# A change to a kernel

A Trainium2 kernel in raw Bass. Each change is traced through the code before it is run; then its result is given, and at the end why.

## The inputs

From the reference program:

~~~python
kernel_name = 'mk_flamingo_gated_d4_seqx_r8_8a6472'
~~~

The reference program's inputs, by name, type and shape:

~~~text
x: float32 [4, 512, 128]
ctx_1024: float32 [4, 77, 128]
mask_BxSxS2_bk0: bool [4, 512, 77]
mask_Bx1x1xS2_bf1: bool [4, 1, 1, 77]
g_xattn: float32 [4]
g_ffn: float32 [4]
L0_xattn_Wq: float32 [128, 128]
L0_xattn_bq: float32 [128]
L0_xattn_Wk: float32 [128, 128]
L0_xattn_bk: float32 [128]
L0_xattn_Wv: float32 [128, 128]
L0_xattn_bv: float32 [128]
L0_xattn_Wo: float32 [128, 128]
L0_xattn_bo: float32 [128]
L0_ffn_router_w: float32 [128, 8]
L0_ffn_router_b: float32 [8]
L0_ffn_expert_w: float32 [8, 128, 128]
L0_ffn_expert_b: float32 [8, 128]
L1_xattn_Wq: float32 [128, 128]
L1_xattn_Wk: float32 [128, 128]
L1_xattn_Wv: float32 [128, 128]
L1_xattn_gq: float32 [128]
L1_xattn_bq: float32 [128]
L1_xattn_gk: float32 [128]
L1_xattn_bk: float32 [128]
L1_xattn_gv: float32 [128]
L1_xattn_bv: float32 [128]
L1_ffn_gate_w: float32 [8, 128]
L1_ffn_wg: float32 [8, 512, 128]
L1_ffn_bg: float32 [8, 512]
L1_ffn_wi: float32 [8, 512, 128]
L1_ffn_bi: float32 [8, 512]
L1_ffn_wo: float32 [8, 128, 512]
L1_ffn_bo: float32 [8, 128]
L2_xattn_Wq: float32 [128, 1024]
L2_xattn_bq: float32 [1024]
L2_xattn_Wk: float32 [128, 1024]
L2_xattn_bk: float32 [1024]
L2_xattn_Wv: float32 [128, 1024]
L2_xattn_bv: float32 [1024]
L2_xattn_Wo: float32 [1024, 128]
L2_xattn_bo: float32 [128]
L2_ffn_g1: float32 [128]
L2_ffn_Wq: float32 [128, 128]
L2_ffn_Wdkv: float32 [128, 64]
L2_ffn_Wuk: float32 [64, 128]
L2_ffn_Wuv: float32 [64, 128]
L2_ffn_Wo: float32 [128, 128]
L2_ffn_g2: float32 [128]
L2_ffn_gate_w: float32 [128, 8]
L2_ffn_w1: float32 [8, 128, 256]
L2_ffn_w2: float32 [8, 256, 128]
L3_xattn_w_q: float32 [128, 128]
L3_xattn_b_q: float32 [128]
L3_xattn_w_k: float32 [128, 128]
L3_xattn_b_k: float32 [128]
L3_xattn_w_v: float32 [128, 128]
L3_xattn_b_v: float32 [128]
L3_xattn_w_o: float32 [128, 128]
L3_xattn_b_o: float32 [128]
L3_ffn_Wp1: float32 [128, 128]
L3_ffn_bp1: float32 [128]
L3_ffn_Wp2: float32 [128, 8]
L3_ffn_bp2: float32 [8]
L3_ffn_W1: float32 [8, 128, 256]
L3_ffn_b1: float32 [8, 256]
L3_ffn_W2: float32 [8, 256, 128]
L3_ffn_b2: float32 [8, 128]
L3_ffn_Wo: float32 [128, 128]
L3_ffn_bo: float32 [128]
~~~

## The kernel

This version passes the check below. Parts that the changes do not touch are left out, as marked.

~~~python
import numpy as np
import concourse.bass as bass
from concourse import mybir
from contextlib import ExitStack
F32 = mybir.dt.float32
BF16 = mybir.dt.bfloat16
F16 = mybir.dt.float16
I32 = mybir.dt.int32
U8 = mybir.dt.uint8
ALU = mybir.AluOpType
ACT = mybir.ActivationFunctionType
AX = mybir.AxisListType
B, S, D = 4, 512, 128
KEYS = 77
H, HD = 16, 8
HD2 = 64
# ... lines 17 to 19 left out
HK = H * KEYS
RG = 4
GK = H // RG * KEYS
CK = B * KEYS
NC = -(-HK // P)
LAST = HK - (NC - 1) * P
E = 8
HID1 = 512
HID2 = 256
J1, J2 = HID1 // P, HID2 // P
LAT = 64
VE = HD + 1
HALF = 4
PIECES = 3
BANK = 512
NEG = -3.0e38
SEL = HID2 + J2 + J2 * D + 1
TOP1, TOP2, TOP2N = 8, 19, 18
RANKS = 17
PLANS = 5
LN_EPS, RMS_EPS = 1e-5, 1e-6
K2 = 2
SLOTS = NT * P * K2 // P + E - 1
EXPERT = 2 * HID1 + 2 * J1 + HID1
# ... lines 44 to 49 left out
X0, F0, X1, F1, X2, MLA, MOE, X3, F3 = range(9)
KV1 = 2
ROUNDS = {X0: 1, F0: 1, X1: 2, F1: 1, X2: 1, MLA: 2, MOE: 1, X3: 1, F3: 1}
TURNED = {X0: 1, F0: 1, X1: 2, F1: 1, X2: 1, MLA: 1, MOE: 0, X3: 1, F3: 1}
# ... lines 54 to 57 left out
X_NEW = {X0: NT, F0: NT, X1: NT, F1: 2 * B, X2: NT, MLA: B, MOE: NT * E, X3: NT, F3: B}
XNEW0 = {s: 2 + sum(X_NEW[i] for i in range(s)) for s in range(10)}
LAYER = {X0: 0, X1: 1, X2: 2, X3: 3}
KV_PS0 = {X0: 0, X1: 1, X2: 2, X3: 2 + H}
# ... lines 62 to 64 left out
E0_LINKS = NT * (HALF - 1)
WARM = {MLA: 8, F3: 6}
FOLDS = 3 * H
# ... lines 68 to 82 left out
VROW = H * 2 * VE
# ... lines 84 to 107 left out
class Tile:
# ... lines 109 to 112 left out
    def slot(self, m):
        return self.k % m
def skewed_loop(eng, steps, total, unroll):
    deep = max(lag for _, lag in steps)
    turns = (total - deep) // unroll
    t = 0
    while t < total + deep:
        if t == deep and turns > 1:
            with eng.Fori(0, turns) as g:
                for i in range(unroll):
                    for f, lag in steps:
                        f(Tile(g, unroll, t + i - lag))
            t += turns * unroll
        else:
            for f, lag in steps:
                if 0 <= t - lag < total:
# ... lines 129 to 137 left out
GROUPS = {
    "a": [("ident", P), ("hm", H), ("hg", H // RG), ("hk", len(HELD)), ("desc", E), ("gates", 8), ("ctxT", CK),
# ... lines 140 to 159 left out
def build(nc, x_in, packed, w_ffn1, w_moe, w_mla, split2, w_ffn3, rope, mask1, mask3, normed1, sums1, out):
    ctx = ExitStack()
    with ctx:
# ... lines 163 to 180 left out
        att = sb("att", [P, 4, HK])
        PT = sb("PT", [P, 2, NC, P])
# ... lines 183 to 197 left out
        mx = sb("mx", [P, 2, H])
        rs = sb("rs", [P, 2, H])
# ... lines 200 to 209 left out
        G = att[:, :, :].rearrange("p a n -> p (a n)")[:, 0:12 * NT * E].rearrange("p (k t e) -> p k t e", k=12, e=E)
# ... lines 211 to 245 left out
        chosen1 = att[:, :, :].rearrange("p a n -> p (a n)")[:, 12 * NT * E:12 * NT * E + 2 * EXPERT]\
# ... lines 247 to 269 left out
        ctx3 = att[:, 3, 0:B * 3 * KEYS].rearrange("p (b i k) -> p b i k", b=B, i=3)
        seen3 = C[:, 2048:2048 + B * 3 * KEYS].rearrange("p (b i k) -> p b i k", b=B, i=3)
        seen, hidden_keys = VBD[:, 0:CK], VBD[:, CK:2 * CK]
        per_batch = VBD[:, 2 * CK:2 * CK + 8 * B].rearrange("p (k b) -> p k b", b=B)
        even = VBD[:, 2 * CK + 8 * B:2 * CK + 8 * B + 32]
# ... lines 275 to 298 left out
        sel = att[:, 0:2, 0:SEL]
# ... lines 300 to 302 left out
        wide = PT[:, :, 0:E, :]
        hsum = PT[:, :, E, :]
        ps = ctx.enter_context(nc.psum_tensor("ps", [P, 8, BANK], F32))
# ... lines 306 to 324 left out
        fold_ps, fold_act, fold_dve = sem("fold_ps"), sem("fold_act"), sem("fold_dve")
        ctx_sb = sem("ctx_projected")
        staged, scores, scores_read, rowmax, shifted = map(sem, ("q_staged", "scores", "scores_read", "rowmax", "shifted"))
        expd, rowsum, recip, probs, probsT_ps, probsT, attn_out = map(
# ... lines 329 to 338 left out
        e0_ps, e0_scaled, e0_added, e0_pair, e0_half, dve_chain = map(
            sem, ("e0_ps", "e0_scaled", "e0_added", "e0_pair", "e0_half", "dve_chain"))
# ... lines 341 to 355 left out
        CREDITS = [(turned, B), (turned_sb, B), (q_ps, B - 1), (q_sb, B - 1), (up_ps, 2), (silu, 2), (down_ps, 4),
                   (x_new, 2), (scores, 2), (scores_read, 1), (shifted, 1), (expd, 2), (probs, 2), (probsT_ps, 6),
# ... lines 358 to 360 left out
        def wait(eng, sm, value):
            if isinstance(value, int) and value <= 0:
                return
            eng.wait_ge(sm, value)
# ... lines 365 to 373 left out
        def heads(a):
            return a.rearrange("p (h k) -> p h k", k=KEYS)
        def by_group(a):
            return a.rearrange("p (g h k) -> p g h k", g=RG, k=KEYS)
        def group_scores(s):
            if s == X2:
                return heads(flat[:, 0:HK])
            return ps[:, 0:RG, 0:GK].rearrange("p g (h k) -> p g h k", k=KEYS)
        def over_group_keys(a):
            return a.rearrange("p (g h) -> p g h", g=RG).unsqueeze(3).to_broadcast([P, RG, H // RG, KEYS])
        SPLIT = H - 6
        def over_keys(a):
            return a.unsqueeze(2).to_broadcast([P, H, KEYS])
        def over_part(a):
            return a.unsqueeze(2).to_broadcast([P, SPLIT, KEYS])
        def fold_of(u):
            if u < H:
                return u, 2
            pair, rest = divmod(u - H, 4)
            return 2 * pair + rest % 2, rest // 2
        def copied_by(u):
            return (fold_dve, u // 3 + 1) if u % 3 == 2 else (fold_act, u - u // 3 + 1)
        def folded(u):
            h, k = fold_of(u)
            return (KBD[:, :, :], C[:, :].rearrange("p (b n) -> p b n", b=B), VWT)[k][:, :, h * KEYS:(h + 1) * KEYS]
        def attended(s, t):
            return ps[:, 6 + t.slot(2), 0:D] if s == X2 else ps[:, 7, t.slot(2) * D:(t.slot(2) + 1) * D]
        def put(name, n):
            return NTH[name, n] + 1
        def read(name, n):
            return READS[name, n]
        def probabilities(n, g):
# ... lines 406 to 411 left out
        def _(sp):
# ... lines 413 to 434 left out
            for j, i in HELD:
                (first, rows), mine = PART[j], slice(i * HD, (i + 1) * HD)
# ... lines 437 to 450 left out
            sp.wait_ge(x_new, XNEW0[X2])
# ... lines 452 to 487 left out
        def _(pe):
# ... lines 489 to 529 left out
            def weighted_bias(n):
                pe.wait_ge(tables_set, 3)
                pe.wait_ge(wT_sb, n + 1)
                for b in range(B):
                    rows = slice(TB * E * b, TB * E * (b + 1))
# ... lines 535 to 539 left out
            def keys_values(s, part=None):
                if s in (X0, X3):
                    l = LAYER[s]
                    pe.wait_ge(*((ld["a"], 16) if s == X0 else (ld["e"], 32)))
                    if part != 2:
                        mm(ps[:, 0 if s == X0 else 2, 0:CK], w(f"{l}wk"), w("ctxT"), start=True, stop=True).then_inc(kv_ps, 1)
                    else:
                        pe.wait_ge(kv_sb, KV_SB0[s] + 1)
                        mm(ps[:, 2, 0:CK], w("rot"), k3_s, start=True, stop=True).then_inc(kv_ps, 1)
# ... lines 549 to 557 left out
                else:
                    pe.wait_ge(out_sb, SLOTS)
                    pe.wait_ge(wo_set, SLOTS)
                    for u in range(FOLDS):
# ... lines 562 to 569 left out
                        mm(ps[:, u % 6, 0:CK], lhs, (kT2, kT2, vT2)[k][c][rows, :], start=True, stop=True).then_inc(fold_ps, 1)
                    pe.wait_ge(fold_act, FOLDS - BY_DVE)
                    pe.wait_ge(fold_dve, BY_DVE)
# ... lines 573 to 581 left out
            def cross(s):
                n0 = tiles_before(s)
                def score(t):
                    pe.wait_ge(staged, t.n + 1)
                    pe.wait_ge(scores_read, t.n + n0 - NT + 1)
                    causal = s == X2 and t.k % TB == 0
                    if s == X2:
                        for c in range(3):
                            a, z = c * BANK, min((c + 1) * BANK, HK)
                            m = mm(flat[:, a:z], qs[:, t.slot(2), :], batch(KBD, t.group)[:, a:z],
                                   start=True, stop=not causal)
                            if causal:
                                m = mm(flat[:, a:z], identb[:, :], cmaskb[:, a:z], start=False, stop=True)
                    else:
                        for g in range(RG):
                            rows = slice(32 * g, 32 * g + 32)
                            m = mm(ps[:, g, 0:GK], qs[rows, t.slot(2), :], batch(KBG, t.group)[rows, :],
                                   start=True, stop=True)
                    m.then_inc(scores, 1)
                def turn_probs(t):
                    pe.wait_ge(probs, t.n + n0 + 3)
                    for k in range(3):
                        pe.wait_ge(probsT, t.n * 3 + 3 * n0 + k + 1)
                        for c in range(4 * k, min(4 * k + 4, NC)):
                            m = P if c < NC - 1 else LAST
                            q = pe.transpose(ps[0:m, (3 if s == X2 else 4) + k, (c % 4) * P:(c % 4 + 1) * P],
                                             att[:, 2 + t.slot(2), c * P:c * P + m], ident)
                        q.then_inc(probsT_ps, 1)
                def product(t):
                    pe.wait_ge(x_new, t.n + XNEW0[s] - (1 if s == X2 else 0))
                    for k in range(3):
                        pe.wait_ge(probsT, t.n * 3 + 3 * n0 + k + 4)
                        for c in range(4 * k, min(4 * k + 4, NC)):
                            m = P if c < NC - 1 else LAST
                            q = mm(attended(s, t), PT[0:m, t.slot(2), c, :],
                                   batch(VW, t.group)[0:m, c * D:(c + 1) * D], start=(c == 0), stop=(c == NC - 1))
                    q.then_inc(attn_out, 1)
                if s != X2:
                    pe.wait_ge(kbd, KEYED[s] + 1)
                if s == X2:
                    pe.wait_ge(vw_bo, 1)
                    pe.wait_ge(bf_done, 2)
                skewed_loop(pe, [(score, 0), (product, 3), (turn_probs, 2)], NT, TB if s == X2 else NT)
# ... lines 625 to 641 left out
            def headwise(s, wo):
                n0, m0 = tiles_before(s), HEADS0[s]
                def score(t):
                    pe.wait_ge(shifted, n0 + t + 1)
# ... lines 646 to 658 left out
                def turn_exp(t, parts):
                    pe.wait_ge(expd, n0 + t + 3)
# ... lines 661 to 669 left out
                def weigh(t):
                    wait(pe, cross_taken, m0 + t)
# ... lines 672 to 712 left out
            def q3(b):
                turned_copied(X3, b)
                pe.wait_ge(q_sb, b + B)
                wait(pe, roped, b)
                mm(ps[:, 6, :], w("3wq"), xT_at[b % 2], start=True, stop=True).then_inc(q_ps, 1)
            def rotate(b):
                pe.wait_ge(q_sb, b + B + 1)
                wait(pe, roped, b)
# ... lines 721 to 764 left out
            def project2(us):
                pe.wait_ge(ld["c"], 16)
                pe.wait_ge(turned_sb, TURN0[F1] + B + 1)
                for u in us:
# ... lines 769 to 772 left out
                    mm(ps[:, u % 6, 0:CK], wt[:, c * D:(c + 1) * D], w("ctxT"), start=True, stop=True).then_inc(kv_ps, 1)
            def dispatch():
# ... lines 775 to 780 left out
                pe.wait_ge(ctx_sb, H)
# ... lines 782 to 865 left out
            def experts0(t):
                wait(pe, e0_scaled, t - 1)
                wait(pe, e0_added, t - 1)
# ... lines 869 to 909 left out
            def second_cross():
# ... lines 911 to 919 left out
                def turn_exp(t, parts):
                    pe.wait_ge(expd, n0 + t + 3)
# ... lines 922 to 981 left out
            def latents(b):
                turned_copied(MLA, b)
                wait(pe, mla_sb, b)
# ... lines 985 to 1033 left out
            def score(step, way):
# ... lines 1035 to 1038 left out
                wait(pe, qk_max, t - RINGS + 1)
                mm(ps[:, 2 * (t % RINGS), 0:(i + 1) * P], queries[0:STACK, n % HOLD, g, i * P:(i + 1) * P],
                   keys[0:STACK, n % HOLD, g, 0:(i + 1) * P], start=True, stop=True).then_inc(qk_ps, 1)
            def score_by_key(step, j):
# ... lines 1043 to 1046 left out
                wait(pe, kq_exp, t - RINGS + 1)
# ... lines 1048 to 1050 left out
            def weigh(n, j):
                u, m = divmod(n, 2)
                b, c = divmod(u, 2)
                if j == 0:
                    if n % 4 == 0:
                        pe.wait_ge(extra_read, read("values", b))
                    if m == 0:
                        wait(pe, oT_sb, u)
# ... lines 1059 to 1102 left out
            def up3(t):
                pe.wait_ge(sel_done, t.n + 1)
                for f in range(J2):
                    mm(ps[:, 4 * t.slot(2) + f, :], sel[:, t.slot(2), f * P:(f + 1) * P], FT[:, cols(t.n)],
                       start=True, stop=True).then_inc(h3_ps, 1)
            def down3(t):
                wait(pe, r3_sb, t.n)
                for f in range(J2):
                    pe.wait_ge(h3_sb, t.n * J2 + f + 1)
                    a = HID2 + J2 + f * D
                    m = mm(ps[:, 2, :], sel[:, t.slot(2), a:a + D], hh3[:, t.slot(2), f, :],
# ... lines 1114 to 1123 left out
        def _(act):
# ... lines 1125 to 1129 left out
            go(hp_s[:, 0:2], w("1gb")[:, 0:2], ACT.Copy, scale=HD ** -0.5).then_inc(tanh_done, 1)
            def turned_copy(s, b, k, copies):
                act.wait_ge(turned, TURN0[s] + k * B + b + 2)
                for dst, scale, bias in copies:
                    if bias is not None:
                        t = go(dst, ps[:, turn_bank(s, b), :], ACT.Identity, scale=scale, bias=bias)
                    elif scale is not None:
                        t = go(dst, ps[:, turn_bank(s, b), :], ACT.Copy, scale=scale)
                    else:
                        t = go(dst, ps[:, turn_bank(s, b), :], ACT.Copy)
                t.then_inc(turned_sb, 1)
            def copy_vw(b, k0):
                vw = VW[:, b, :, :].rearrange("p c n -> p (c n)")
                go(vw[:, 0:4 * D], ps[:, k0, :], ACT.Copy)
                go(vw[:, 4 * D:8 * D], ps[:, k0 + 1, :], ACT.Copy)
                go(vw[:, 8 * D:9 * D], ps[:, k0 + 2, 0:D], ACT.Copy)
                return go(vw[0:LAST, 9 * D:10 * D], ps[0:LAST, k0 + 2, D:2 * D], ACT.Copy)
            def keys_values(s, part=None):
                if s in (X0, X3):
# ... lines 1149 to 1152 left out
                    if part in (0, None):
                        act.wait_ge(kv_ps, KV_PS0[s] + 1)
                        go(k_to, ps[:, k0, 0:CK], ACT.Identity, bias=b_[:, 1:2]).then_inc(kv_sb, 1)
                    if s == X0:
                        act.wait_ge(kv_ps, KV_PS0[X1] + 1)
                        for half in range(2):
                            go(raw_rows[:, half * 4 * D:(half + 1) * 4 * D], ps[0:KEYS, 2 + half, :], ACT.Copy)
                        go(bias_h, ps[:, 0, 3 * P:4 * P], ACT.Copy, scale=tg[:, 0:1])
                        go(means_s, ps[:, 0, 0:D], ACT.Copy, scale=2.0 / D).then_inc(kv_sb, 1)
                else:
                    for u in range(FOLDS):
                        if u % 3 != 2:
                            act.wait_ge(fold_ps, u + 1)
                            go(folded(u), ps[:, u % 6, 0:CK].rearrange("p (b k) -> p b k", k=KEYS), ACT.Copy)\
                                .then_inc(fold_act, 1)
                    for b in range(B):
                        act.wait_ge(fold_ps, FOLDS + b + 1)
                        copy_vw(b, 3 * (b % 2)).then_inc(fold_act, 1)
            def cross(s, scale):
                n0 = tiles_before(s)
                k0 = 3 if s == X2 else 4
                def stage(t):
                    act.wait_ge(scores, t.n + n0 + 1)
                    go(qs[:, t.slot(2), :], FT[:, bass.ds(t.n * P, P)], ACT.Copy).then_inc(staged, 1)
                def exponent(t):
                    act.wait_ge(shifted, t.n + n0 + 2)
                    act.wait_ge(probsT_ps, t.n * 3 + 3 * n0 + 3)
                    go(att[:, 2 + t.slot(2), :], att[:, t.slot(2), :], ACT.Exp, scale=scale).then_inc(expd, 1)
                def evacuate(t):
                    act.wait_ge(attn_out, t.n + n0 + 1)
                    for k in range(3):
                        act.wait_ge(probsT_ps, t.n * 3 + 3 * n0 + k + 7)
                        if k < 2:
                            go(PT[:, t.slot(2), 4 * k:4 * k + 4, :].rearrange("p c n -> p (c n)"), ps[:, k0 + k, :],
                               ACT.Copy).then_inc(probsT, 1)
                        else:
                            go(PT[:, t.slot(2), 8, :], ps[:, k0 + 2, 0:P], ACT.Copy)
                            go(PT[0:LAST, t.slot(2), 9, :], ps[0:LAST, k0 + 2, P:2 * P], ACT.Copy).then_inc(probsT, 1)
                skewed_loop(act, [(stage, 0), (evacuate, 3), (exponent, 1)], NT, TB)
            def first_values(s, n):
                act.wait_ge(vbd, 1 if s == X0 else 4)
                (j, i), m = HELD[n], PART[HELD[n][0]][1]
                mine = slice(i * HD, (i + 1) * HD)
                act.wait_ge(vw_ps, j + 1 + (0 if s == X0 else 3))
                go(VH[0:m, :, j, :, mine], ps[0:m, V_BANK[s][j], :].rearrange("p (b g r) -> p b g r", b=B, g=RG)[:, :, :, mine],
                   ACT.Copy, scale=w("hk", m)[:, n:n + 1]).then_inc(vw_sb, 1)
            def head_values(n):
# ... lines 1200 to 1203 left out
                if n == VWIDE - 1:
                    go(bias_h, ps[:, 2, 3 * P:4 * P], ACT.Copy, scale=tg[:, 3:4]).then_inc(vw_sb, 1)
                    return
                (j, i), pair = HELD[n - len(HELD)], n - len(HELD)
                m, mine = PART[j][1], slice(i * HD, (i + 1) * HD)
                go(OH[0:m, :, j, mine], ps[0:m, 2, 0:3 * P].rearrange("p (b j r) -> p b j r", b=B, j=3)[:, :, j, 0:HD],
                   ACT.Copy, scale=w("hk", m)[:, pair:pair + 1]).then_inc(vw_sb, 1)
            def turned_x3(b):
# ... lines 1212 to 1214 left out
                go(xT_at[b % 2], ps[:, 7, :], ACT.Copy).then_inc(turned_sb, 1)
            def queries3(b):
                act.wait_ge(q_ps, 2 * B + b + 1)
                go(FT[:, cols(b)], ps[:, 6, :], ACT.Identity, bias=w("3b")[:, 0:1]).then_inc(q_sb, 1)
            def headwise(s, scale):
                n0, m0 = tiles_before(s), HEADS0[s]
                def exponent(t):
                    act.wait_ge(shifted, n0 + t + 2)
                    act.wait_ge(probsT_ps, 3 * (n0 + t) + 3)
                    go(att[:, 2 + t % 2, :], att[:, t % 2, :], ACT.Exp, scale=scale).then_inc(expd, 1)
                def take(t):
# ... lines 1226 to 1228 left out
                    go(taken_h[:, t % 2, :], ps[:, 7, 2 * P:3 * P], ACT.Copy, scale=tg[:, LAYER[s]:LAYER[s] + 1])\
                        .then_inc(cross_taken, 1)
                def copy_turned(t, parts):
                    act.wait_ge(attn_out, n0 + t + 2)
                    for j in parts:
                        a, m = PART[j]
                        act.wait_ge(probsT_ps, 3 * (n0 + t) + j + 7)
                        go(PH[0:m, RG * j:RG * (j + 1), :].rearrange("p c n -> p (c n)"), ps[0:m, 4 + j, :], ACT.Copy)\
# ... lines 1237 to 1262 left out
            def gate_exp(n, chain, src, dst):
                act.wait_ge(gate_chain, chain)
                go(dst, src, ACT.Exp).then_inc(exp_gate, 1)
            def copy_wT(n):
                act.wait_ge(wT_ps, n + 1)
                go(wT_s, ps[:, 2, 0:P], ACT.Copy).then_inc(wT_sb, 1)
# ... lines 1269 to 1288 left out
            def routed():
                def rows(j):
# ... lines 1291 to 1293 left out
                    go(pickedT[:, j % 2, :], ps[:, j % 2, 0:P], ACT.Copy).then_inc(got_sb, 1)
                def swish(j):
# ... lines 1296 to 1298 left out
                    for c in range(J1):
# ... lines 1300 to 1302 left out
                        go(sg1[:, k, c * P:(c + 1) * P], ps[:, 2 + 2 * k, c * P:(c + 1) * P], ACT.Silu,
                           bias=chosen1[:, k, at:at + 1]).then_inc(silu1, 1)
                def weigh(j):
# ... lines 1306 to 1309 left out
                    go(result[:, j % SENT, :], ps[:, 6 + j % 2, 0:D], ACT.Copy, scale=weight[:, j % RING:j % RING + 1])\
# ... lines 1311 to 1321 left out
            def normed_half(h):
                if h == 2:
                    act.wait_ge(offset_set, 2)
                for i in range(2):
                    k = 2 * h + i
                    go(xn_s[:, 2 * (h % 2) + i, :], x[:, k, :], ACT.Identity, scale=rstd[:, k:k + 1],
                       bias=offset[:, k:k + 1]).then_inc(s_xn, 1)
            def turned_half(h):
                act.wait_ge(side_ps, side_turn(h) + 1)
                go(xnT_s[:, h % 2 * 2 * P:(h % 2 + 1) * 2 * P], half_of(h), ACT.Copy).then_inc(side_sb, 1)
            def queries_half(h):
                act.wait_ge(side_ps, side_query(h) + 1)
                go(FT[:, 2 * h * P:2 * (h + 1) * P], half_of(h), ACT.Identity, bias=w("0b")[:, 0:1]).then_inc(side_sb, 1)
# ... lines 1335 to 1343 left out
            go(FT[:, cols(0)], ps[:, 7, :], ACT.Identity, bias=w("0b")[:, 0:1]).then_inc(q_sb, 1)
            normed_half(2)
            normed_half(3)
            headwise(X0, HD ** -0.5)
            starts(act, F0)
            for b in range(B):
                turned_copy(F0, b, 0, [(FT[:, cols(b)], None, None)])
            gate_exp(0, 3, G[:, 1, :, :], G[:, 2, :, :])
            def scale0(t):
                act.wait_ge(e0_ps, t + 1)
                wait(act, e0_pair, t - 1)
                wait(act, e0_half, t - 1)
                for e in range(HALF):
                    m = go(wide[:, t % 2, e, :], ps[:, 6 * (t % 2) + e // 4, e % 4 * D:(e % 4 + 1) * D], ACT.Copy,
                           scale=w_all[:, t, e:e + 1])
                m.then_inc(e0_scaled, 1)
            def context1():
                act.wait_ge(turned, TURN0[X1] + 1)
                go(kT_s, ps[:, 4, 0:CK], ACT.Identity, scale=w("1gb")[:, 2:3], bias=w("1gb")[:, 3:4])\
                    .then_inc(turned_sb, 1)
            act.wait_ge(ld["b"], 32)
# ... lines 1365 to 1371 left out
            def turned_x(b):
# ... lines 1373 to 1375 left out
                go(xT_at[b % 2], ps[:, 5 - b % 2, :], ACT.Copy).then_inc(turned_sb, 1)
            def queries1(b):
                act.wait_ge(turned, TURN0[X1] + B + b + 2)
                act.wait_ge(tanh_done, 2)
                go(FT[:, cols(b)], ps[:, 5 - b % 2, :], ACT.Identity, scale=hp_s[:, 0:1],
                   bias=hp_s[:, 1:2]).then_inc(turned_sb, 1)
            def normed_q1(b):
# ... lines 1383 to 1385 left out
                for i in range(TB):
                    k = b * TB + i
                    go(xn_at[nth % 2][:, i, :], ps[:, Q1_BANK[b], i * D:(i + 1) * D], ACT.Identity,
                       scale=rstd[:, k:k + 1], bias=offset[:, k:k + 1]).then_inc(s_xn, 2)
# ... lines 1390 to 1398 left out
            def second_cross():
                n0, m0 = tiles_before(X1), HEADS0[X1]
                def exponent(t):
                    act.wait_ge(shifted, n0 + t + 2)
                    go(att[:, t % 4, :], att[:, t % 4, :], ACT.Exp).then_inc(expd, 1)
                def take(t):
                    act.wait_ge(attn_out, n0 + t + 3)
                    act.wait_ge(cross_ps, m0 + t)
                    go(taken_h[:, :, :].rearrange("p a n -> p (a n)"), ps[:, 7, 0:2 * P], ACT.Copy).then_inc(cross_taken, 1)
                def copy_turned(t):
                    act.wait_ge(attn_out, n0 + t + 2)
                    for j, (a, m) in enumerate(PART):
                        act.wait_ge(probsT_ps, 3 * (n0 + t) + j + 7)
                        go(PH[0:m, RG * j:RG * (j + 1), :].rearrange("p c n -> p (c n)"), ps[0:m, 4 + j, :], ACT.Copy)\
# ... lines 1413 to 1426 left out
            def take_projected(us):
                for u in us:
                    c = u // 2
                    act.wait_ge(kv_ps, KV_PS0[X2] + u + 1)
                    go((kT2, vT2)[u % 2][c], ps[:, u % 6, 0:CK], ACT.Identity,
                       bias=w("2b")[:, 8 + 8 * (u % 2) + c:9 + 8 * (u % 2) + c]).then_inc(ctx_sb, 1)
# ... lines 1433 to 1435 left out
            take_projected(range(TB, H))
            copy_wT(1)
            for b in range(B):
                act.wait_ge(wb_ps, B + b + 1)
                go(weighted[:, b * TB:(b + 1) * TB, :].rearrange("p t d -> p (t d)"), ps[:, 2 + b, :], ACT.Copy)\
                    .then_inc(wb_sb, 1)
            act.wait_ge(plan_chain, PLANS)
            routed()
            keys_values(X2)
            for b in range(B):
                turned_copy(X2, b, 0, [(FT[:, cols(b)], None, None)])
            act.wait_ge(turned_sb, TURN0[X2] + B + 1)
            cross(X2, HD2 ** -0.5)
            starts(act, MLA)
            act.wait_ge(ld["d"], 16)
            for b in range(B):
                turned_copy(MLA, b, 0, [(FT[:, cols(b)], w("mg")[:, 0:1], None)])
                act.wait_ge(mla_ps, b + 1)
                go(c_s[0:LAT, cols(b)], ps[0:LAT, 6, :], ACT.Copy).then_inc(mla_sb, 1)
                if b == 0:
                    act.wait_ge(first_ps, 1)
                    go(q_rest, ps[:, 4, :], ACT.Copy, scale=HD ** -0.5).then_inc(q_flat, 1)
                elif b == 1:
                    act.wait_ge(first_ps, 2)
                    go(k_rest, ps[:, 5, :], ACT.Copy).then_inc(k_flat, 1)
            act.wait_ge(ones_set, 4)
            def beside(name, n):
# ... lines 1463 to 1466 left out
                if name == "keys":
                    act.wait_ge(k_split, n)
                    go(k_rest, bank, ACT.Copy).then_inc(k_flat, 1)
# ... lines 1470 to 1472 left out
                elif name == "queries":
                    act.wait_ge(q_split, n)
                    go(q_rest, bank, ACT.Copy, scale=HD ** -0.5).then_inc(q_flat, 1)
# ... lines 1476 to 1478 left out
                elif name == "values":
                    for i in range(TB):
                        half = held_at[n % 2][:, i * VROW:(i + 1) * VROW].rearrange("p (r k) -> p r k", k=4 * VE)
                        for m in range(2):
                            a = m * 3 * VE
                            t = go(half[:, :, a:a + HD], bank[:, i * P:(i + 1) * P]
                                   .rearrange("p (r m d) -> p r m d", m=2, d=HD)[:, :, m, :], ACT.Copy)
                elif name == "turn":
                    wait(act, neg_set, n)
                    t = go(negT[SIGNS:SIGNS + PIECES * WAYS, :], ps[SIGNS:SIGNS + PIECES * WAYS, 7, :], ACT.Copy)
                elif name == "rows":
                    t = go(FT[:, cols(n)], bank, ACT.Copy, scale=w("mg")[:, 1:2])
                else:
                    t = go(oT_s, bank, ACT.Copy)
                t.then_inc(extra_read, 1)
            def exponent(step, j):
                n, g = divmod(step, WAYS)
                t = WAYS * step + j
                if g == 0 and j == 0:
                    wait(act, pv_ps, n - 1)
                act.wait_ge(kq_ps, t + 1)
                go(probabilities(n, g)[:, j * S:j * S + S - j * P], ps[:, 2 * (t % RINGS) + 1, 0:S - j * P], ACT.Exp)\
                    .then_inc(kq_exp, 1)
            for k in STEPS:
                if k >= 13 and (k - 13) % 8 == 0 and (k - 13) // 8 < UNITS:
# ... lines 1504 to 1507 left out
                    go(oT, ps[:, 6, :], ACT.Copy).then_inc(oT_sb, 1)
# ... lines 1509 to 1522 left out
            go(hp_s[:, :], w("gates")[:, 0:B], ACT.Exp)
# ... lines 1524 to 1529 left out
            go(hp_s[:, :], ps[:, 6, 0:B], ACT.Gelu, bias=w("bp1")).then_inc(pol_sb, 1)
            def gelu3(t):
                sl = t.slot(2)
                wait(act, r3_ps, t.n - 1)
                for f in range(J2):
                    act.wait_ge(h3_ps, t.n * J2 + f + 1)
                    go(hh3[:, sl, f, :], ps[:, 4 * sl + f, :], ACT.Gelu, bias=sel[:, sl, HID2 + f:HID2 + f + 1])\
                        .then_inc(h3_sb, 1)
            def result3(t):
                act.wait_ge(r3_ps, t.n + 1)
                wait(act, o3_ps, t.n)
                go(r_s[:, :, :].rearrange("p i d -> p (i d)"), ps[:, 2, :], ACT.Identity,
                   bias=sel[:, t.slot(2), SEL - 1:SEL]).then_inc(r3_sb, 1)
            skewed_loop(act, [(result3, 1), (gelu3, 0)], B, 2)
        @block.gpsimd
        def _(pool):
# ... lines 1546 to 1550 left out
            def root(n, b, var=ve, out=rstd, rounds=1):
                pool.wait_ge(s_ve, n + 1)
                at = slice(b * TB, (b + 1) * TB)
# ... lines 1554 to 1562 left out
            def cross(s):
                n0 = tiles_before(s)
                def normalize(t):
                    pool.wait_ge(recip, t.n + n0 + 1)
                    p = heads(att[:, 2 + t.slot(2), :])
                    tt(p, p, over_keys(ri[:, t.slot(2), :]), ALU.mult).then_inc(probs, 1)
                skewed_loop(pool, [(normalize, 0)], NT, TB)
            def second_cross():
                n0 = tiles_before(X1)
                def shift(t):
                    pool.wait_ge(rowmax, n0 + t + 1)
                    a = heads(att[:, t % 4, :])
                    tt(a, a, over_keys(mx[:, t % 2, :]), ALU.subtract).then_inc(shifted, 1)
# ... lines 1576 to 1578 left out
                for k in range(NT + 6):
                    if 0 <= k - 1 < NT:
                        shift(k - 1)
# ... lines 1582 to 1617 left out
            set_offset(0, slice(TB, NT), ROUND0[X0] + B)
            pool.wait_ge(ld["b"], 32)
            pool.tensor_scalar(C[:, 0:NT * KEYS], mask_u8[:, :], 1.0e9, -1.0e9, ALU.mult, ALU.add).then_inc(tables_set, 1)
            for n, name in enumerate(("0eb", "1bo")):
                tt(bias_rows[n].rearrange("p (i d) -> p i d", d=D), w(name).unsqueeze(1).to_broadcast([P, TB, D]),
                   w("hg").unsqueeze(2).to_broadcast([P, TB, D]), ALU.mult).then_inc(tables_set, 1)
            headwise(X0)
            root(ROUND0[F0] + B - 1, B - 1)
            for r in range(KV1):
                root(ROUND0[X1] - KV1 + r, r)
            def sum0(t):
                pool.wait_ge(e0_scaled, t + 1)
                a = wide[:, t % 2, 0:HALF // 2, :]
                tt(a, a, wide[:, t % 2, HALF // 2:HALF, :], ALU.add).then_inc(e0_pair, 1)
                pool.wait_ge(e0_pair, t + 1)
                if t >= 2:
                    pool.wait_ge(x_new, XNEW0[F0] + t - 1)
                tt(hsum[:, t % 2, :], wide[:, t % 2, 0, :], wide[:, t % 2, 1, :], ALU.add).then_inc(e0_half, 1)
            pool.wait_ge(s_xn, TB * ROUND0[X1])
            for k, op in enumerate((ALU.mult, ALU.add)):
                if k == 1:
                    pool.wait_ge(kv_chain, 1)
                tt(kv_rows[1], kv_rows[1], w("1gv", KEYS)[:, k * D:(k + 1) * D].unsqueeze(1).to_broadcast([KEYS, TB, D]), op)\
                    .then_inc(kv_chain, 1)
            for t in range(NT):
                sum0(t)
            for b in range(B):
                root(ROUND0[X1] + 2 * b + 1, b, rounds=2)
                set_offset(b + 1, slice(b * TB, (b + 1) * TB), ROUND0[X1] + 2 * (b + 1))
# ... lines 1647 to 1666 left out
            def add_routed(b):
                at = slice(b * TB, (b + 1) * TB)
# ... lines 1669 to 1675 left out
            roots(X2)
# ... lines 1677 to 1681 left out
            pool.wait_ge(scores, tiles_before(X2) + 3)
            fill(0)
            cross(X2)
# ... lines 1685 to 1690 left out
            def split(side, b, ops):
                rest, pieces, chain, flat_set = ((k_rest, k_pieces, k_chain, k_flat), (q_rest, q_pieces, q_chain, q_flat))[side]
                done, spilled = ((k_split, k_spilled), (q_split, q_spilled))[side]
                for op in ops:
                    if op == 0:
                        pool.wait_ge(flat_set, b + 1)
                        wait(pool, spilled, 16 * b)
                        t = pool.tensor_copy(pieces[:, 0, :], rest)
                    elif op == 1:
                        t = tt(rest, rest, pieces[:, 0, :], ALU.subtract)
                    elif op == 2:
                        t = pool.tensor_copy(pieces[:, 1, :], rest)
                    else:
                        tt(pieces[:, 2, :], rest, pieces[:, 1, :], ALU.subtract).then_inc(done, 1)
# ... lines 1705 to 1721 left out
            def split_max(n):
# ... lines 1723 to 1730 left out
                tt(rest, rest, piece(0), ALU.subtract).then_inc(nm_chain, 1)
# ... lines 1732 to 1734 left out
                tt(piece(2), rest, piece(1), ALU.subtract).then_inc(nm_split, 1)
                pool.wait_ge(nm_split, n + 1)
            def spread(n):
                wait(pool, diag_set, WAYS * n - 2)
                pool.wait_ge(extra_read, read("turn", n))
                rows = slice(SIGNS, SIGNS + PIECES * WAYS)
# ... lines 1741 to 1771 left out
            for b in range(B):
                t = tt(KBG[:, b, :].rearrange("p (h k) -> p h k", k=KEYS),
                       k3_s[:, b * KEYS:(b + 1) * KEYS].unsqueeze(1).to_broadcast([P, H // RG, KEYS]),
                       w("hg").unsqueeze(2).to_broadcast([P, H // RG, KEYS]), ALU.mult)
# ... lines 1776 to 1780 left out
        def _(dve):
            v = nc.vector
            tt, ts, stt = v.tensor_tensor, v.tensor_scalar, v.scalar_tensor_tensor
            def moments(n, src, b, rms=None, rows=P, of_rows=None):
# ... lines 1785 to 1791 left out
                at = slice(b * TB, (b + 1) * TB)
# ... lines 1793 to 1800 left out
                else:
                    ts(ve[0:rows, at], var, LN_EPS, None, ALU.add).then_inc(s_ve, 1)
            def normed(n, n_turn, src, dst, b, rms=None, rows=P, rounds=1):
                dve.wait_ge(s_rstd, n + 1)
                if n_turn is not None:
                    wait(dve, turned, n_turn)
                for i in range(TB):
                    k = b * TB + i
                    if rms is not None:
                        ts(dst(i), src(i), rms[0:rows, k:k + 1], None, ALU.mult).then_inc(s_xn, 1)
                    else:
                        ts(dst(i), src(i), mv[0:rows, k, 0:1], rstd[0:rows, k:k + 1], ALU.subtract, ALU.mult)\
# ... lines 1813 to 1835 left out
            def block_keys(s):
# ... lines 1837 to 1841 left out
                for b in range(B):
                    t = tt(dst[:, b], kT_s[:, b * KEYS:(b + 1) * KEYS].unsqueeze(1).to_broadcast([P, H // RG, KEYS]),
                           w("hg").unsqueeze(2).to_broadcast([P, H // RG, KEYS]), ALU.mult)
# ... lines 1845 to 1848 left out
                    .then_inc(vw_bo, 1)
            def cross(s):
                n0 = tiles_before(s)
                def add_to_scores(t):
                    dve.wait_ge(scores, t.n + n0 + 3)
                    dve.wait_ge(expd, t.n + n0 + 1)
                    tt(att[:, t.slot(2), :], flat[:, 0:HK], batch(C[:, :].rearrange("p (b n) -> p b n", b=B), t.group),
                       ALU.add).then_inc(scores_read, 1)
                def largest(t):
                    dve.wait_ge(scores_read, t.n + n0 - NT + 2)
                    v.tensor_reduce(mx[:, t.slot(2), :], heads(att[:, t.slot(2), :]), AX.X, ALU.max).then_inc(rowmax, 1)
                def shift(t):
                    a = heads(att[:, t.slot(2), :])
                    dve.wait_ge(rowmax, t.n + n0 + 1)
                    tt(a, a, over_keys(mx[:, t.slot(2), :]), ALU.subtract).then_inc(shifted, 1)
                def total(t):
                    dve.wait_ge(expd, t.n + n0 + 3)
                    v.tensor_reduce(rs[:, t.slot(2), :], heads(att[:, 2 + t.slot(2), :]), AX.X, ALU.add)\
                        .then_inc(rowsum, 1)
                def invert(t):
                    dve.wait_ge(rowsum, t.n + 1)
                    dve.wait_ge(probs, t.n + n0 + 1)
                    v.reciprocal(ri[:, t.slot(2), :], rs[:, t.slot(2), :]).then_inc(recip, 1)
                def early_moments(t):
                    if isinstance(t.n, int) and 0 <= t.n - (NT - TB) < EARLY:
                        b = t.n - (NT - TB)
                        dve.wait_ge(x_new, XNEW0[s] + (b + 1) * TB)
                        moments(ROUND0[s + 1] + b, rows_of(x, b), b)
                        if s in (X0, X1) and b == EARLY - 1:
                            for n in range(AHEAD):
                                normed_rows(s + 1, n)
                def update(t):
                    dve.wait_ge(attn_out, t.n + n0 + 3)
                    xt = x[:, bass.ds(t.n, 1), :].rearrange("p t d -> p (t d)")
                    stt(xt, attended(s, t), tg[:, LAYER[s]:LAYER[s] + 1], xt, ALU.mult, ALU.add)\
                        .then_inc(x_new, 1)
                steps = [(add_to_scores, 0), (total, 1), (largest, 0), (invert, 1), (shift, 0)]
                skewed_loop(dve, steps + [(update, 3), (early_moments, 3)], NT, TB)
            def headwise(s):
                n0, m0 = tiles_before(s), HEADS0[s]
                def largest(t):
                    dve.wait_ge(scores, n0 + t + 3)
                    v.tensor_reduce(mx[:, t % 2, :].rearrange("p (g h) -> p g h", g=RG), group_scores(s), AX.X, ALU.max)\
                        .then_inc(rowmax, 1)
                def shift(t):
                    dve.wait_ge(rowmax, n0 + t + 1)
                    dve.wait_ge(expd, n0 + t + 1)
                    tt(by_group(att[:, t % 2, :]), group_scores(s), over_group_keys(mx[:, t % 2, :]), ALU.subtract)\
                        .then_inc(shifted, 1)
                def divide(t):
                    dve.wait_ge(attn_out, n0 + t + 3)
                    wait(dve, cross_ps, m0 + t - 1)
# ... lines 1901 to 1903 left out
                for k in range(NT + 2):
                    if k < NT:
                        largest(k)
                        shift(k)
# ... lines 1908 to 1921 left out
            def second_cross():
                n0, m0 = tiles_before(X1), HEADS0[X1]
                def add_mask(t):
                    dve.wait_ge(scores, n0 + t + 3)
                    dve.wait_ge(probsT_ps, 3 * (n0 + t - 3) + 6)
                    m = mneg[:, t:t + 1, :].to_broadcast([P, H, KEYS]).rearrange("p (g h) k -> p g h k", g=RG)
                    tt(by_group(att[:, t % 4, :]), group_scores(X1), m, ALU.add).then_inc(scores_read, 1)
                def largest(t):
                    dve.wait_ge(scores_read, t + 2)
                    dve.wait_ge(shifted, n0 + t)
                    v.tensor_reduce(mx[:, t % 2, :], heads(att[:, t % 4, :]), AX.X, ALU.max).then_inc(rowmax, 1)
                def divide(t):
# ... lines 1934 to 1939 left out
                    stt(by_head(weighed_h[:, t % 2, :]), by_head(ps[:, 7, 2 * P:3 * P]), tg[:, 1:2],
                        ri[:, t % 2, :].unsqueeze(2).to_broadcast([P, H, HD]), ALU.mult, ALU.mult).then_inc(probs, 1)
                for k in range(NT + 4):
# ... lines 1943 to 1946 left out
                    if k < NT:
                        largest(k)
# ... lines 1949 to 1955 left out
            def gate(s, n, base, tanh):
# ... lines 1957 to 1963 left out
                def first_largest(src, k, m, m2):
                    c.link(v.tensor_reduce(one(m), src, AX.X, ALU.max))
                    c.link(tt(g(k), src, wide_(one(m)), ALU.subtract))
                    c.link(stt(g(k + 1), g(k), 0.0, desc, ALU.is_ge, ALU.mult))
                    c.link(v.tensor_reduce(one(m2), g(k + 1), AX.X, ALU.max))
                    c.link(tt(g(k + 1), g(k + 1), wide_(one(m2)), ALU.is_equal))
                    return g(k + 1)
                if s == F0:
                    c.link(tt(g(0), lg, w("0rb").unsqueeze(1).to_broadcast([P, NT, E]), ALU.add))
                    c.link(v.tensor_reduce(one(0), g(0), AX.X, ALU.max))
                    c.link(tt(g(1), g(0), wide_(one(0)), ALU.subtract))
                    c.link(stt(g(5), g(1), 0.0, desc, ALU.is_ge, ALU.mult))
                    c.link(v.tensor_reduce(one(1), g(5), AX.X, ALU.max))
                    c.link(tt(g(5), g(5), wide_(one(1)), ALU.is_equal))
                    dve.wait_ge(exp_gate, n + 1)
                    c.link(v.tensor_reduce(one(2), g(2), AX.X, ALU.add))
# ... lines 1980 to 1987 left out
                c.link(v.tensor_reduce(one(2), g(6), AX.X, ALU.max))
                c.link(tt(g(7), g(6), wide_(one(2)), ALU.subtract))
                c.link(stt(g(8), g(7), 0.0, desc, ALU.is_ge, ALU.mult))
                c.link(v.tensor_reduce(one(3), g(8), AX.X, ALU.max))
                c.link(tt(G[:, 10, :, 0:1], one(2), one(0), ALU.subtract))
# ... lines 1993 to 1995 left out
                c.link(ts(one(4), ex, 1.0, None, ALU.add))
                c.link(v.reciprocal(one(5), one(4)))
                if tanh is not None:
                    c.link(ts(one(5), one(5), tanh, None, ALU.mult))
# ... lines 2000 to 2010 left out
            def largest_expert(half, src, k, m, m2):
                g, one, wide_ = of_half(half)
                c = moe_chain
                c.link(v.tensor_reduce(one(m), src, AX.X, ALU.max))
                c.link(tt(g(k), src, wide_(one(m)), ALU.subtract))
                c.link(stt(g(k + 1), g(k), 0.0, w("desc").unsqueeze(1).to_broadcast([P, NT // 2, E]), ALU.is_ge, ALU.mult))
                c.link(v.tensor_reduce(one(m2), g(k + 1), AX.X, ALU.max))
# ... lines 2018 to 2115 left out
            def dispatch():
# ... lines 2117 to 2124 left out
                tt(xn1[:, :, D + 1:ROW], G[:, 3, :, 6:7], G[:, 3, :, 5:6], ALU.subtract).then_inc(rows_set, 1)
# ... lines 2126 to 2139 left out
                slot = G[:, 0:2, :, :]
# ... lines 2141 to 2162 left out
                c.link(ts(owner[:, :], plan[:, 0, :], float(E - 1), 0.0, ALU.min, ALU.max))
# ... lines 2164 to 2169 left out
                c.link(ts(plan[:, 1, :], plan[:, 0, :], float(NT * P), -float(NT * P), ALU.is_ge, ALU.mult))
                stt(plan[:, 2, :], row_ps[:, 0, :], -1.0, w("spare"), ALU.add, ALU.mult)
                c.link(tt(src_row[:, :], plan[:, 0, :], plan[:, 1, :], ALU.add))
                ts(plan[:, 1, :], plan[:, 1, :], -1.0 / (NT * P), None, ALU.mult)
                c.link(tt(dst_row[:, :], plan[:, 0, :], plan[:, 2, :], ALU.add))
                assert c.k == PLANS, c.k
            def routed():
# ... lines 2177 to 2206 left out
                def take_weight(j):
# ... lines 2208 to 2211 left out
                    ts(weight[:, r:r + 1], picked[:, r, D + 1:ROW], plan[:, 1, j:j + 1], picked[:, r, D:D + 1],
# ... lines 2213 to 2253 left out
            def add_experts(t):
                dve.wait_ge(e0_ps, t + 1)
                xt = x[:, t, :]
                for e in range(HALF, E):
# ... lines 2258 to 2262 left out
            def add_scaled(t):
                dve.wait_ge(e0_half, t + 1)
                dve.wait_ge(e0_added, t + 1)
                tt(x[:, t, :], x[:, t, :], hsum[:, t % 2, :], ALU.add).then_inc(x_new, 1)
# ... lines 2267 to 2292 left out
            dve.wait_ge(tables_set, 1)
            second_cross()
            starts(dve, F1)
            norm_x(F1, EARLY)
            gate(F1, 1, TOP1, tg[:, 5:6])
            dispatch()
            routed()
            dve.wait_ge(ld["c"], 16)
            for u in range(2, FOLDS, 3):
                dve.wait_ge(fold_ps, u + 1)
                v.tensor_copy(folded(u), ps[:, u % 6, 0:CK].rearrange("p (b k) -> p b k", k=KEYS)).then_inc(fold_dve, 1)
            for b in range(B):
                dve.wait_ge(x_new, XNEW0[F1] + B + b + 1)
                moments(ROUND0[X2] + b, rows_of(x, b), b)
            starts(dve, X2)
            dve.wait_ge(ld["d"], 16)
            v.tensor_copy(heads(cmaskb[:, :]), w("2cm").unsqueeze(1).to_broadcast([P, H, KEYS])).then_inc(bf_done, 1)
            for b in range(B):
                normed(ROUND0[X2] + b, TURN0[X2] + b, rows_of(x, b), xn_of(TURN0[X2] + b), b)
            add_output_bias(X2)
            dve.wait_ge(fold_dve, BY_DVE)
            cross(X2)
# ... lines 2315 to 2323 left out
            mean_squares(slice(0, 3 * TB), B - 1, 1)
            ts(msq[:, 0:3 * TB], msq[:, 0:3 * TB], RMS_EPS, None, ALU.add).then_inc(s_ve, B - 1)
            normed(n0, None, rows_of(x, 0), rows_of(y, 0), 0)
            mean_squares(slice(3 * TB, NT), B, 2)
            ts(msq[:, 3 * TB:NT], msq[:, 3 * TB:NT], RMS_EPS, None, ALU.add).then_inc(s_ve, 1)
# ... lines 2329 to 2337 left out
            def largest(step, way):
                n, g = divmod(step, WAYS)
                t, i = WAYS * step + way, TB - 1 - way
                if g == 0 and way == 0:
                    wait(dve, nm_split, n - 1)
                dve.wait_ge(qk_ps, t + 1)
                wait(dve, qk_max, t - 1)
# ... lines 2345 to 2373 left out
            for k in STEPS:
                if 0 <= k + LEAD < TB * QUADS:
                    for way in range(WAYS):
                        largest(k + LEAD, way)
# ... lines 2378 to 2394 left out
            ts(bo3[:, :], w("3fbo"), 0.3, None, ALU.mult).then_inc(y_set, 1)
# ... lines 2396 to 2410 left out
            c.link(v.tensor_reduce(one(0), G3[:, 0, :, :], AX.X, ALU.max))
            c.link(tt(G3[:, 1, :, :], G3[:, 0, :, :], one(0).to_broadcast([P, B, E]), ALU.subtract))
            c.link(stt(G3[:, 5, :, :], G3[:, 1, :, :], 0.0, of(w("desc")), ALU.is_ge, ALU.mult))
            c.link(v.tensor_reduce(one(1), G3[:, 5, :, :], AX.X, ALU.max))
            c.link(ts(G3[:, 4, :, 0:1], one(1), -1.0, float(E), ALU.mult, ALU.add))
            c.link(ts(chosen[:, :].unsqueeze(2), G3[:, 4, :, 0:1], float(E - 1), 0.0, ALU.min, ALU.max))
# ... lines 2417 to 2420 left out
            def select(t):
                wait(dve, r3_ps, t.n - 1)
                wait(dve, r3_sb, t.n - 1)
                v.tensor_copy(sel[:, t.slot(2), :], W3F[:, bass.ds(expert[t.n], 1), :].rearrange("p e n -> p (e n)"))\
# ... lines 2425 to 2496 left out
    at = np.array([HD * h + r // WAYS % HD for r, h in enumerate(head_of)])
# ... lines 2498 to 2548 left out
~~~

## The check

Each version is built for the chip and then run in the instruction-level simulator with its race detector on. The run must end, and the outputs must be finite and agree with the reference within bounds. A version can fail by a data race, a semaphore race, a deadlock, NaN or inf, wrong values, a read of memory that it has not written, or a refusal by the build. The simulator fills memory that was never written with NaN and refuses most reads of bytes that still belong to an earlier tile. The race detector takes semaphore waits and drains, with what follows from them, as order. Queue order serves between TensorE's matmuls and transposes, except in the row-tile case below; on another engine it does not order a compute instruction's write after an earlier compute instruction's read, whatever the distance. It also counts as data races, when nothing orders them, two engines on one PSUM bank and 32-partition quadrant, reads included; two matmuls from different row tiles of one tiling mode into one bank and quadrant; and two Pool instructions in which different Q7 cores both read or both write the same 16 partitions, the cores being counted from each operand's start partition. A wait on an engine's compute instruction covers its earlier compute instructions. Most reads of SBUF or PSUM bytes last written under another tensor's name are refused, padding included.

## Change 1, to the kernel above

~~~diff
--- before.py
+++ after.py
@@ -29,7 +29,7 @@
 J1, J2 = HID1 // P, HID2 // P
 LAT = 64
 VE = HD + 1
-HALF = 4
+HALF = 5
 PIECES = 3
 BANK = 512
 NEG = -3.0e38
@@ -1351,7 +1351,7 @@
             gate_exp(0, 3, G[:, 1, :, :], G[:, 2, :, :])
             def scale0(t):
                 act.wait_ge(e0_ps, t + 1)
-                wait(act, e0_pair, t - 1)
+                wait(act, e0_pair, 2 * (t - 1))
                 wait(act, e0_half, t - 1)
                 for e in range(HALF):
                     m = go(wide[:, t % 2, e, :], ps[:, 6 * (t % 2) + e // 4, e % 4 * D:(e % 4 + 1) * D], ACT.Copy,
@@ -1627,12 +1627,15 @@
                 root(ROUND0[X1] - KV1 + r, r)
             def sum0(t):
                 pool.wait_ge(e0_scaled, t + 1)
-                a = wide[:, t % 2, 0:HALF // 2, :]
-                tt(a, a, wide[:, t % 2, HALF // 2:HALF, :], ALU.add).then_inc(e0_pair, 1)
-                pool.wait_ge(e0_pair, t + 1)
+                a = wide[:, t % 2, 0:2, :]
+                tt(a, a, wide[:, t % 2, 2:4, :], ALU.add).then_inc(e0_pair, 1)
+                pool.wait_ge(e0_pair, 2 * t + 1)
+                a = wide[:, t % 2, 0, :]
+                tt(a, a, wide[:, t % 2, 1, :], ALU.add).then_inc(e0_pair, 1)
+                pool.wait_ge(e0_pair, 2 * t + 2)
                 if t >= 2:
                     pool.wait_ge(x_new, XNEW0[F0] + t - 1)
-                tt(hsum[:, t % 2, :], wide[:, t % 2, 0, :], wide[:, t % 2, 1, :], ALU.add).then_inc(e0_half, 1)
+                tt(hsum[:, t % 2, :], wide[:, t % 2, 0, :], wide[:, t % 2, 4, :], ALU.add).then_inc(e0_half, 1)
             pool.wait_ge(s_xn, TB * ROUND0[X1])
             for k, op in enumerate((ALU.mult, ALU.add)):
                 if k == 1:
~~~

### Trace

1. The diff, hunk by hunk.
- Hunk 1: `HALF` goes from 4 to 5. It reaches `E0_LINKS = NT * (HALF - 1)`, the `range(HALF)` loop of `scale0` on ScalarE, and the `range(HALF, E)` loop of `add_experts` on VectorE.
- Hunk 2: the `e0_pair` wait in `scale0` becomes `2 * (t - 1)`.
- Hunk 3: `sum0` on Pool gets a second add and a second `e0_pair` increment and wait. The final add into `hsum` reads `wide` rows 0 and 4.

2. Sizes. S = 512, B = 4 and 128 rows a tile give NT = 16, taking P = 128 from the shapes. D = 128, E = 8. `wide = PT[:, :, 0:E, :]` has 8 rows a slot and `hsum = PT[:, :, E, :]` is row 8. HK = 1232 gives NC = 10, so row 4 lies inside `wide` and apart from `hsum`. No tensor grows.

3. Banks read by ScalarE. `scale0` reads `ps[:, 6 * (t % 2) + e // 4, e % 4 * D:(e % 4 + 1) * D]`.
- Before, e = 0..3 gave `e // 4` = 0: bank 0 for even t, bank 6 for odd t.
- After, e = 4 gives `e // 4` = 1 and `e % 4` = 0. For t = 0 it reads bank 1, columns 0:128. For t = 1 it reads bank 7, for t = 8 bank 1, for t = 15 bank 7, always on all 128 partitions.
- Eight experts of 128 fp32 columns fill two banks of 512, so experts 4..7 of a tile share the second bank.

4. Banks read by VectorE. `add_experts(t)` begins with `dve.wait_ge(e0_ps, t + 1)` and loops `for e in range(HALF, E)`, which is now e = 5, 6, 7. Its body is left out. The printed lines still fix where the data lies. ScalarE's formula places expert e at bank `6 * (t % 2) + e // 4`. TensorE's `experts0` waits on both `e0_scaled` and `e0_added` before it refills, so both engines read the tile's PSUM output. With HALF = 4 the split fell on the bank boundary: ScalarE had the first bank, VectorE the second. With HALF = 5, experts 5..7 stay in bank 1 (or 7), columns 128:512, beside expert 4.

5. Is ScalarE's read of bank 1 ordered against VectorE's reads of bank 1, at t = 0?
- ScalarE waits: `act.wait_ge(e0_ps, 1)`. `wait(act, e0_pair, -2)` and `wait(act, e0_half, -1)` return at once, since `wait` skips values ≤ 0.
- VectorE waits: `dve.wait_ge(e0_ps, 1)` only, among the printed lines.
- Both are released by the same TensorE increment. ScalarE waits on nothing from VectorE's `add_experts(0)` for tile 0.
- VectorE learns of `e0_scaled` through `dve.wait_ge(e0_half, t + 1)` in `add_scaled(t)`. That function also waits on `e0_added >= t + 1`, which by its name is the end of `add_experts(t)`; the increment is left out. So `add_scaled(0)` follows `add_experts(0)` on the VectorE queue and cannot order those reads after ScalarE's.
- The diff adds no wait between the two engines.

The reads touch disjoint columns, 0:128 against 128:512. The Trainium skill, in "PSUM — Partial Sum Buffer", states that a ScalarE read and a VectorE read on one bank and quadrant collide even at disjoint columns, and that the guard goes by bank and quadrant. The check counts this pair as a data race, reads included. The race stands at tile 0, bank 1, in all four quadrants.

6. Middle and last trips. At t = 8 ScalarE waits on `e0_ps >= 9`, `e0_pair >= 14`, `e0_half >= 7`. `e0_half >= 7` means `sum0(6)` is done, which waited on `x_new >= XNEW0[F0] + 5`, so `add_scaled(4)`. That is far behind `add_experts(8)`. At t = 15 the chain reaches `add_scaled(11)` only. The unordered pair recurs on every tile, alternating banks 1 and 7.

7. TensorE refill against the new ScalarE read. `m.then_inc(e0_scaled, 1)` sits on the last copy, now e = 4. `wait(pe, e0_scaled, t - 1)` for tile t means `scale0(t - 2)` is finished, and that tile used the same banks. The overwrite of bank 1 or 7 is ordered by that line. The first read follows `e0_ps >= t + 1`; where `experts0` increments it is left out.

8. `e0_pair` counts. `sum0(t)` now adds 2. At t = 0 the values are 1 and 2, with waits at 1 and 2. At t = 8 the waits are 17 and 18; at t = 15 they are 31 and 32. Each wait follows the increment that meets it on the same queue, so none blocks for ever. ScalarE at t = 2 waits for 2, which is both adds of `sum0(0)`; at t = 15 it waits for 28, the end of `sum0(13)`'s pair adds. The slot is the same parity. Only Pool increments it, in order, each add behind a wait on the one before.

9. SBUF in `wide`.
- Row 4 is written by `scale0(t)` as a view of `PT` and read by Pool behind `pool.wait_ge(e0_scaled, t + 1)`.
- The rewrite at t + 2 waits on `e0_half >= t + 1`, the increment on the add that reads rows 0 and 4.
- The three Pool adds are chained by the two `e0_pair` waits, and all operands start at partition 0 and lie in SBUF, which is legal for Pool.
- The printed `add_experts` names `xt` and not `wide`; the rest of its body is left out.

10. Values. Row 0 becomes w0 + w2, row 1 becomes w1 + w3, then row 0 becomes the sum of all four, and `hsum` adds w4. VectorE covers 5..7. All eight experts count once, and `w_all[:, t, 4:5]` is inside E = 8.

11. `E0_LINKS`. The old value 16 × 3 = 48 equals NT × (E − HALF − 1): four VectorE steps a tile, three links between them. The formula `NT * (HALF - 1)` matched only because HALF = E − HALF. It now gives 64, while three steps a tile would give 32 links. A wait on `dve_chain` built from `E0_LINKS` could then never be met. Its uses are left out, so this stays a possibility. A base for later links would act after the F0 tiles, later than tile 0.

12. Weighing. The bank conflict of step 5 needs no particular timing: no semaphore path joins the two reads, and it arises on the first tile of stage F0. It rests on printed waits plus the PSUM layout from ScalarE's index. The `E0_LINKS` mismatch is possible, unseen, and likely later. The Pool counts, the SBUF accesses and the arithmetic close. The forecast is a data race, ScalarE and VectorE both reading PSUM bank 1 at t = 0.

Verdict before the run: it fails with a data race (chance of passing: 4 in 100).

### Result

The version failed with a data race.

~~~text
PsumBankConflict: PSUM bank conflict (core 0): Activation READ(ps) and the earlier DVE READ(ps) both use PSUM bank 1, partitions 0-31, and nothing orders them: the earlier instruction is DVE instruction #198 and engine Activation is only synchronized with DVE instructions through #193.
Prior Instruction I-11852 : DVE TensorScalarPtr wait:S[e0_ps]>=1 out=[dt.float32@x_set:[[2048, 128], [1, 128]]] in=[dt.float32@ps_set+640:[[4096, 128], [1, 128]], dt.float32@w_all_set+5:[[128, 128], [1, 1]], dt.float32@x_set:[[2048, 128], [1, 128]]] op0=AluOpType.mult reverse0=False op1=AluOpType.add reverse1=False apply_transpose=False is_tensor_scalar_addr=False is_scalar_tensor_tensor=True is_tensor_tensor_scan=False negate_second_output=False  update:S[dve_chain]++1
Current Instruction I-7647 : ACT Activation out=[dt.float32@PT_set+512:[[2560, 128], [1, 128]]] in=[dt.float32@ps_set+512:[[4096, 128], [1, 128]], 0, dt.float32@w_all_set+4:[[128, 128], [1, 1]], 0] func=ActivationFunctionType.Copy  update:S[e0_scaled]++1
~~~

## Trying a fix

Step 5 found it: ACT I-7647 reads expert 4 at `ps_set+512`, DVE I-11852 expert 5 at `ps_set+640`, both bank 1. ScalarE must wait for `e0_added` before expert 4, keeping the new split. Step 11's slip in `E0_LINKS` is mended too.

~~~diff
--- before.py
+++ after.py
@@ -63,5 +63,5 @@
 HEADS0 = {X0: 0, X1: NT, X3: 2 * NT}
 KEYED = {X0: 0, X1: 1, X3: 2}
-E0_LINKS = NT * (HALF - 1)
+E0_LINKS = NT * (E - HALF - 1)
 WARM = {MLA: 8, F3: 6}
 FOLDS = 3 * H
@@ -1355,4 +1355,6 @@
                 wait(act, e0_half, t - 1)
                 for e in range(HALF):
+                    if e == 4:
+                        act.wait_ge(e0_added, t + 1)
                     m = go(wide[:, t % 2, e, :], ps[:, 6 * (t % 2) + e // 4, e % 4 * D:(e % 4 + 1) * D], ACT.Copy,
                            scale=w_all[:, t, e:e + 1])
~~~

The `e0_added` wait puts all three VectorE reads of the tile before expert 4's read, and `e0_scaled` still guards the refill. VectorE needs nothing from `scale0(t)` to finish `add_experts(t)`, so no cycle arises. `E0_LINKS` becomes 32, two links a tile. The main risk is the left-out body of `add_experts`: a `dve_chain` wait there with stride `HALF - 1` would ask for four links a tile and deadlock at tile 1. Chance of passing: 56 in 100.

The patched version passed the check.

The run confirms that the race is gone (the patched version was not run on a chip). The patch cures the fault and keeps `HALF = 5`; it gives up the overlap of expert 4's copy with `add_experts(t)`. "ScalarE must wait" is too strong: VectorE could wait for `e0_scaled` instead. The place of the `e0_added` increment and the uses of `E0_LINKS` are left out, so both hunks rest partly on guesses; no run tested the second alone.

## Why change 1 failed

Two engines may not access one PSUM bank and quadrant unordered, reads against reads and disjoint columns included; the message and the Trainium skill ("PSUM — Partial Sum Buffer") agree. Before the change the split fell on a bank boundary, 4 × 128 = 512 columns. A chip would be harmed when the two reads coincide: by that page, they raise `PSUM_COLLISION` (status 1004) and mostly return wrong data.

The trace in hindsight. Steps 3 to 5 decided the case, and they hold.

Step 4 rested on the left-out body of `add_experts`; the message confirms its layout for expert 5. Step 5 inferred from the name where `e0_added` is incremented, and the pass of the patched version agrees with that without showing the line. Step 7 left the `e0_ps` increment open, and no message shows it.

Step 11's possible second fault stays unproven. The failing run stopped at the race, and the patched version changed `E0_LINKS` to 32 together with the new wait, so neither run shows what 64 would have done. The patched version ended, so the left-out `dve_chain` waits can be met when `HALF` is 5 and `E0_LINKS` is 32.

To carry over. When a constant moves the split of one PSUM result between ScalarE and VectorE, compute the bank of the last piece on one side and the first on the other. If they share a bank and quadrant, semaphore waits must order the two accesses, directly or through another engine, even for reads of disjoint columns.
